# A change to a kernel

A Trainium2 kernel in raw Bass for eight cores. Each change is traced through the code before it is run; then its result is given, and at the end why.

## The inputs

From the reference program:

~~~python
kernel_name = 'mk_early_fusion_d4_tok_img1024_r4_436ead'
~~~

The reference program's inputs, by name, type and shape, before any split over the cores:

~~~text
x: float32 [4, 1, 512, 256]
txt: float32 [4, 32, 256]
L0_tok_W_qkv: float32 [256, 768]
L0_tok_b_qkv: float32 [768]
L0_tok_W_out: float32 [256, 256]
L0_tok_b_out: float32 [256]
L0_tok_ln_gamma: float32 [256]
L0_tok_ln_beta: float32 [256]
L0_attn_Wqkv: float32 [768, 256]
L0_attn_Wout: float32 [256, 256]
L0_attn_alpha: float32 [16, 8]
L0_attn_beta: float32 [16, 8]
L0_ffn_t_emb: float32 [4, 256]
L0_ffn_sw1: float32 [256, 512]
L0_ffn_sb1: float32 [512]
L0_ffn_sw3: float32 [256, 512]
L0_ffn_sb3: float32 [512]
L0_ffn_sw2: float32 [512, 256]
L0_ffn_sb2: float32 [256]
L0_ffn_w1: float32 [8, 256, 256]
L0_ffn_b1: float32 [8, 256]
L0_ffn_w2: float32 [8, 256, 256]
L0_ffn_b2: float32 [8, 256]
L1_attn_Wq: float32 [256, 256]
L1_attn_Wk: float32 [256, 256]
L1_attn_Wv: float32 [256, 256]
L1_attn_Wo: float32 [256, 256]
L1_ffn_enc_w: float32 [256, 512]
L1_ffn_enc_b: float32 [512]
L1_ffn_s2c_w: float32 [512, 64]
L1_ffn_s2c_b: float32 [64]
L1_ffn_r_w1: float32 [64, 64]
L1_ffn_r_b1: float32 [64]
L1_ffn_r_w2: float32 [64, 8]
L1_ffn_r_b2: float32 [8]
L1_ffn_e_w1: float32 [8, 64, 256]
L1_ffn_e_b1: float32 [8, 256]
L1_ffn_e_w2: float32 [8, 256, 64]
L1_ffn_e_b2: float32 [8, 64]
L1_ffn_c2s_w: float32 [64, 512]
L1_ffn_c2s_b: float32 [512]
L1_ffn_dec_w: float32 [512, 256]
L1_ffn_dec_b: float32 [256]
L1_ffn_ln_g: float32 [256]
L1_ffn_ln_b: float32 [256]
L2_attn_Wq: float32 [256, 1024]
L2_attn_Wk: float32 [256, 1024]
L2_attn_Wv: float32 [256, 1024]
L2_attn_Wr: float32 [1024, 256]
L2_ffn_ln1_g: float32 [256]
L2_ffn_ln1_b: float32 [256]
L2_ffn_Wqkv: float32 [256, 768]
L2_ffn_bqkv: float32 [768]
L2_ffn_Wo: float32 [256, 256]
L2_ffn_bo: float32 [256]
L2_ffn_ln2_g: float32 [256]
L2_ffn_ln2_b: float32 [256]
L2_ffn_gate_w: float32 [256, 8]
L2_ffn_W1: float32 [8, 256, 1024]
L2_ffn_b1: float32 [8, 1024]
L2_ffn_W2: float32 [8, 1024, 256]
L2_ffn_b2: float32 [8, 256]
L2_ffn_rW1: float32 [256, 1024]
L2_ffn_rb1: float32 [1024]
L2_ffn_rW2: float32 [1024, 256]
L2_ffn_rb2: float32 [256]
L2_ffn_coef_w: float32 [256, 2]
L2_ffn_coef_b: float32 [2]
L3_attn_ln_g: float32 [256]
L3_attn_ln_b: float32 [256]
L3_attn_w_qkv: float32 [768, 256]
L3_attn_b_qkv: float32 [768]
L3_attn_w_ent: float32 [1, 256]
L3_attn_b_ent: float32 [1]
L3_attn_w_out: float32 [256, 256]
L3_attn_b_out: float32 [256]
L3_ffn_w12: float32 [8, 1024, 256]
L3_ffn_w3: float32 [8, 256, 512]
L3_ffn_gate_w: float32 [8, 256]
~~~

## The kernel

This version passes the check below. Parts that the changes do not touch are left out, as marked.

~~~python
import concourse.bass as bass
from concourse import mybir
from contextlib import ExitStack, contextmanager
F32 = mybir.dt.float32
BF16 = mybir.dt.bfloat16
F32R = mybir.dt.float32r
ALU = mybir.AluOpType
ACT = mybir.ActivationFunctionType
AX = mybir.AxisListType
P = 128
B = 4
CORES = 8
S_IMG, S_TXT = 512, 32
T = S_IMG + S_TXT
# ... lines 15 to 22 left out
E = 8
# ... lines 24 to 39 left out
VECTORS = [
    ("zero", 4), ("eps5", 1), ("eps6", 1), ("eps5_5", 1), ("eps5_6", 1), ("root_half", 1), ("half", 1), ("minus_one", 1),
    ("tok_bq", 2), ("tok_bk", 2), ("tok_bo", 2), ("tok_g", 2), ("tok_b", 2),
    ("f0_sb1", 4), ("f0_sb3", 4), ("f0_sb2", 2), ("f0_b1", 16), ("f0_b2", 16),
    ("f1_enc", 4), ("f1_s2c", 1), ("f1_rb1", 1), ("f1_eb1", 16), ("f1_c2s", 4), ("f1_dec", 2),
    ("f1_g", 2), ("f1_b", 2),
    ("a2_g1", 2), ("a2_b1", 2), ("a2_bq", 2), ("a2_bk", 2), ("a2_bo", 2), ("a2_g2", 2), ("a2_b2", 2),
    ("f2_rb1", 8), ("f2_rb2", 2),
    ("a3_g", 2), ("a3_b", 2), ("a3_bq", 2), ("a3_bk", 2), ("a3_bo", 2),
# ... lines 49 to 55 stand in the diff
            ("own_k", P // 2), ("before", P), ("ones", P)]
TABLE = [("sizes", E * -(-T // SLOTS)), ("earlier", E * E), ("numbers", BLOCKS * E), ("place", 1), ("block_slots", BLOCKS),
         ("slots", BLOCKS * SLOTS)]
def columns(table):
    at, out = 0, {}
# ... lines 61 to 73 left out
def keep_busy(pe, env, bank, times):
    for _ in range(times):
        pe.matmul(env["ps"][:, bank, :], env["c16"]("ident"), env["filler"], start=True, stop=True)
# ... lines 77 to 82 left out
        def sem(name):
            s = scope_of_sems.enter_context(nc.semaphore(f"{label}_{name}"))
            numbers.append(s.num)
            return s
# ... lines 87 to 94 left out
        self.eng, self.sem, self.n = eng, sem, 0
# ... lines 96 to 99 left out
def layer_norm(nc, env, label, src, dst, n, eps, gamma=None, beta=None, add_to=None,
               prefetch=(), project=None, again=None):
    ps, vec = env["ps"], env["vec"]
    half = n // 2
    pieces = [(0, half), (half, n)]
    with stage(nc, label, clear=False) as (block, sb, sem):
# ... lines 106 to 119 left out
        mean_ready, centered, squared, var_ready, log_ready, rstd_ready, step = map(
            sem, ("mean_ready", "centered", "squared", "var_ready", "log_ready", "rstd_ready", "step"))
# ... lines 122 to 128 left out
        def _(pe):
            def projection(i, mc):
                a, b = pieces[i]
# ... lines 132 to 134 left out
            def mean(i):
                a, b = pieces[i]
# ... lines 137 to 142 left out
            def variance(i):
                a, b = pieces[i]
# ... lines 145 to 171 left out
        def _(act):
            act.preload_act_table_set("natural_log_exp_and_others")
            for i, (a, b) in enumerate(pieces):
# ... lines 175 to 177 left out
            for i in range(2):
                act.wait_ge(var_ready, i + 1)
                if again:
# ... lines 181 to 185 left out
                    if dst is dst2:
                        continue
# ... lines 188 to 193 left out
        def _(dve):
            chain = Chain(dve, step)
            def add(i, mc):
                a, b = pieces[i]
# ... lines 198 to 202 left out
                else:
                    t = scaled[:, KC * i + mc, :]
                    chain(dve.tensor_scalar(t, p, vec(bo, mc), factor, ALU.add, ALU.mult))
# ... lines 206 to 210 left out
            for i, (a, b) in enumerate(pieces):
# ... lines 212 to 219 left out
            for i, (a, b) in enumerate(pieces):
                if again:
                    dve.wait_ge(rstd2_ready, i + 1)
                    for c in range(KC):
                        v = dve.tensor_tensor(dst2[:, c, a:b], dst[:, c, a:b], rstd2[:, i, :], ALU.mult)
                        v.then_inc(centered_read, 1)
                    for c in range(KC):
                        dve.wait_ge(centered_read, KC * i + c + 1)
                        chain(dve.tensor_scalar(dst2[:, c, a:b], dst2[:, c, a:b], vec(gamma2, c), vec(beta2, c),
                                                ALU.mult, ALU.add))
                    if dst is dst2 or i == 0:
                        continue
                dve.wait_ge(rstd_ready, i + 1)
                for c in range(KC):
                    chain(dve.tensor_tensor(dst[:, c, a:b], dst[:, c, a:b], rstd[:, i, :], ALU.mult))
                    if gamma:
                        chain(dve.tensor_scalar(dst[:, c, a:b], dst[:, c, a:b], vec(gamma, c), vec(beta, c),
                                                ALU.mult, ALU.add))
                    if add_to is not None:
                        chain(dve.tensor_tensor(add_to[:, c, a:b], add_to[:, c, a:b], dst[:, c, a:b], ALU.add))
        if again and dst is not dst2:
            @block.gpsimd
            def _(pool):
                a, b = pieces[0]
                pool.wait_ge(centered_read, KC)
                pool.wait_ge(rstd_ready, 1)
                for c in range(KC):
                    pool.tensor_tensor(dst[:, c, a:b], dst[:, c, a:b], rstd[:, 0, :], ALU.mult).then_inc(pool_done, 1)
# ... lines 248 to 251 left out
    for k, step in enumerate(main):
# ... lines 253 to 257 left out
def attention_order(wide, poly, bias, heads, nch, nqch, parts, in_prob, in_smax):
# ... lines 259 to 261 left out
    def maxima(g, h):
        return [] if poly else [("smax", g, h + 1 - in_smax[t], t) for t in range(nqch) if (h + 1) % in_smax[t] == 0]
    def ahead(g):
        out = stacks(g, 0) + stacks(g, 1) + maxima(g, 0) + stacks(g, 2) + maxima(g, 1) + stacks(g, 3)
        return out + (maxima(g, 2) + [("mrow", g, 0)] + maxima(g, 3) if not poly else [])
    def sums(g, t, part):
        last = t == nch - 1 and part == parts[t] - 1
        return [("av", g, t, part)] + ([("ocopy", g)] if last else [])
    steps = []
    if wide:
        values = [("value", t, w) for w in range(2) for t in range(nch)]
        first = stacks(0, 0) + maxima(0, 0) + maxima(0, 1)
        steps += first[:2] + mixed(values, first[2:]) + [("mrow", 0, 0)]
        before, due = None, []
        for g in range(groups):
            probs = [("prob", g, t, h) for t in range(nch) for h in range(heads)]
# ... lines 278 to 283 left out
            for s in main:
                if s[0] != "prob":
                    steps.append(s)
                    continue
# ... lines 288 to 296 left out
        for part in range(parts[nch - 1]):
            steps += (due if part == 0 else []) + sums(*before, part)
        steps += [("project", 2), ("norm", groups - 1), ("project_more", 2)]
    else:
# ... lines 301 to 303 left out
        two = 2 * len(stacks(0, 0))
        steps += [("value", t, 0) for t in range(2)] + first[:two]
        steps += mixed(first[two:], [("value", t, 0) for t in range(2, nch)] +
                       ([] if bias else [("dense", side, 1) for side in sides]))
        deferred = [] if poly else [("mrow", 0, 2)]
        waiting, due, since, to_norm = [], [], 0, []
        for g in range(groups):
            probs = [("prob", g, t, h) for t in range(nch) for h in range(0, heads, in_prob[t])]
# ... lines 312 to 315 left out
            for s in main:
                if s[0] != "prob":
                    steps.append(s)
                    continue
                oldest = divmod(g * nch + s[2] - 2, nch)
# ... lines 321 to 326 left out
                if t == 0 and h == 1:
                    steps += deferred
                    deferred = [] if poly else [("mrow", g + 1, 2)]
                since += 1
                if waiting and since >= 2 and (t < nch - 1 or g + 1 == groups or nqch > 4 and not poly):
# ... lines 332 to 341 left out
    for s in steps:
        if s is None:
            continue
# ... lines 345 to 347 left out
def attention(nc, env, label, x, n, wqkv, out, causal=False, poly=False, bias=False, wide=False,
              bq="zero", bk="zero", bv=None, gate=None, exp_scale=1.0, own=False, prefetch=(), rounded=None, wo=None):
    ps, vec, c32, c16, row = env["ps"], env["vec"], env["c"], env["c16"], env["row"]
    heads = 2 if wide else 4
# ... lines 352 to 356 left out
    prob_bufs = 3
    mrows = P if bias else PART_ROWS
    krows = P if bias else MAX_ROW + MAX_PARTS
    m = n // 2 if own else n
    cut = m if m <= BANK else 256 if causal and not wide else n // 2
    toks, qtoks = windows(n), windows(m)
# ... lines 363 to 369 stand in the diff
        if side == "q" and own:
            return own_tokens(x[:, c, :])[:, a:b]
        return x[:, c, a:b]
    def q_pieces(t):
        a = q_start(t)
        return [(i, max(a, lo), hi) for i, (lo, hi) in enumerate([(0, cut), (cut, m)]) if hi > max(a, lo)]
    def key_end(t):
        return min(P * (t + 1) * n // m, n) if hard else n
    def q_start(t):
        return P * t * m // n if hard else 0
    in_prob = [max(k for k in ((1, 2, 4) if hard else (1,)) if k == 1 or k * (m - q_start(t)) <= BANK)
               for t in range(nch)]
    in_smax = [2 if hard and 2 * key_end(t) <= BANK else 1 for t in range(nqch)]
    steps = attention_order(wide, poly, bias, heads, nch, nqch, [len(q_pieces(t)) for t in range(nch)],
                            in_prob, in_smax)
    block_uses = [heads // k for k in in_prob]
    def probs_of(block_no, h=0):
        g, t = divmod(block_no, nch)
        return g * sum(block_uses) + sum(block_uses[:t]) + -(-h // in_prob[t])
    def columns_of(step):
        kind = step[0]
        if kind in ("dense", "stack"):
# ... lines 392 to 394 left out
        if kind == "prob":
# ... lines 396 to 398 left out
    for step in steps:
        if step[0] in UNPLACED:
            continue
# ... lines 402 to 405 left out
        before = {held_by[k] for k in range(first, first + count)} - {None}
# ... lines 407 to 409 left out
    def pieces_of(use, a, b):
        first, count, _, _ = place[use]
        w = (b - a) // count
        return [(first + i, a + i * w, a + i * w + w) for i in range(count)]
# ... lines 414 to 421 left out
    with stage(nc, label) as (block, sb, sem):
# ... lines 423 to 430 left out
        value = sb("value", [P, nch, NH, HD2 if wide else VW], F32)
        prob = sb("prob", [P, prob_bufs * heads, m], F32)
# ... lines 433 to 437 left out
        gates = sb("gates", [P, nch], F32)
        filled = [sem(f"filled{i}") for i in range(RING)]
        fixes_ready = sem("fixes_ready")
        set_up, prefetched = sem("set_up"), sem("prefetched")
        high_ready, low_ready = {s: sem(f"high_ready_{s}") for s in sides}, {s: sem(f"low_ready_{s}") for s in sides}
        pool_step, dve_step = sem("pool_step"), sem("dve_step")
        values_read, values_ready, gate_ready = sem("values_read"), sem("values_ready"), sem("gate_ready")
        maxes_taken = sem("maxes_taken")
# ... lines 446 to 452 stand in the diff
        last_reader = {("dense", s): low_ready[s] for s in sides}
        last_reader |= {("stack", "k"): k_read if wide else k_stacked,
                        ("stack", "q"): q_read if wide else q_stacked, "value": values_read,
                        "smax": maxes_taken, "mrow": mrows_ready, "prob": exps_ready, "norm": logs_ready}
        kind_of = {step[-1]: tuple(step[:2]) if step[0] in ("dense", "stack") else step[0]
                   for step in steps if step[0] not in UNPLACED}
        nth, seen = {}, {}
# ... lines 460 to 463 left out
        def q_by_act(g):
            return g == 0 and not wide and not poly
# ... lines 466 to 477 left out
        def mask_parts(pieces, window, stretch):
            start, lo = window
            zero, first, end = (int(k * stretch) for k in (start, start + lo, start + P))
            return [(bank, a, max(a, first), min(b, end), zero) for bank, a, b in pieces if max(a, first) < min(b, end)]
        def mask_into(pe, parts, mask, at):
            for bank, a, u, v, zero in parts:
                mm = pe.matmul(ps[:, bank, at + u - a:at + v - a], c16("ident"), mask[:, u - zero:v - zero],
# ... lines 485 to 493 left out
        def _(pe):
# ... lines 495 to 504 left out
            for no, step in enumerate(steps):
                kind, use = step[0], step[-1]
                if kind not in UNPLACED:
                    for earlier in place[use][3]:
                        if no < first_av and not bias and kind_of[earlier][0] == "dense":
                            keep_busy(pe, env, RING, 6 if nth[earlier] == KC else 3)
                        pe.wait_ge(last_reader[kind_of[earlier]], nth[earlier])
# ... lines 512 to 515 left out
                elif kind == "dense":
                    _, side, mc, _ = step
                    for bank, a, b in pieces_of(use, 0, across(side)):
                        if side == "b":
                            mm = pe.matmul(ps[:, bank, 0:b - a], env["alpha_beta"][0:24, mc * P:mc * P + P],
                                           c32("trig")[0:24, a:b], start=True, stop=True)
                            continue
# ... lines 523 to 527 left out
                elif kind == "value":
                    _, t, w, _ = step
                    a = toks[t][0]
# ... lines 531 to 536 left out
                elif kind == "stack":
# ... lines 538 to 543 left out
                    for bank, a, b in pieces_of(use, 0, across(side)):
                        if wide:
# ... lines 546 to 549 left out
                            continue
# ... lines 551 to 559 left out
                elif kind == "smax":
                    _, g, h0, t, _ = step
                    a = qtoks[t][0]
# ... lines 563 to 566 left out
                        if g < (1 if paired else 2) and h0 == 0:
                            pe.wait_ge(set_up, g + 2)
                            if wide:
                                pe.wait_ge(fixes_ready, g + 1)
                    last = key_end(t)
# ... lines 572 to 578 stand in the diff
                                          start=True, stop=False, skip_group_check=True)
                            mm = pe.matmul(ps[:, bank, at:at + v - u], qst2[g % 2][0:mrows, h, a:a + P],
                                           kst2[g % k_bufs][0:mrows, stack_of(h), u:v], start=not wide,
                                           stop=not to_mask, skip_group_check=True)
                        if to_mask:
                            mm = mask_into(pe, to_mask, mask_q, at)
                    mm.then_inc(ready(use)[0], 1)
                elif kind == "mrow":
                    _, g, h, _ = step
                    pe.wait_ge(mparts_ready, g * pairs + h // 2 + 1)
                    for i in range(min(heads, 2)):
                        out16 = ps[:, place[use][0] + i, :].bitcast(BF16)
                        for t, (a, lo) in enumerate(qtoks):
                            mm = pe.transpose(out16[MAX_ROW:MAX_ROW + MAX_PARTS, a + lo:a + P],
                                              mparts[g % 2][lo:P, t, h + i, :], c16("ident")[lo:P, lo:P])
                    mm.then_inc(ready(use)[0], 1)
                elif kind == "prob":
                    _, g, t, h0, _ = step
                    a = toks[t][0]
                    if t == 0:
                        if poly:
                            pe.wait_ge(*k_ready(g, h0))
                            pe.wait_ge(q_stacked, g * heads + h0 + 1)
                        else:
                            pe.wait_ge(mrows_ready, g * pairs + h0 // 2 + 1)
                    k = PART_ROWS if poly else krows
                    first = q_start(t)
# ... lines 606 to 612 stand in the diff
                                          start=True, stop=False, skip_group_check=True)
                            mm = pe.matmul(ps[:, bank, at:at + v - u], kst2[g % k_bufs][0:k, stack_of(h), a:a + P],
                                           qst2[g % 2][0:k, h, u:v], start=not wide, stop=not to_mask,
                                           skip_group_check=True)
                        if to_mask:
                            mm = mask_into(pe, to_mask, mask_k, at)
                    mm.then_inc(ready(use)[0], 1)
                elif kind == "av":
                    _, g, t, part = step
                    lo = toks[t][1]
                    block_no = g * nch + t
# ... lines 624 to 630 stand in the diff
                    start, stop = t == 0, t == nch - 1
                    i, u, v = q_pieces(t)[part]
                    o = u - (cut if i else 0)
                    for h in range(heads):
                        mm = pe.matmul(ps[sum_rows * h:sum_rows * h + sum_rows, sum_bank(g, i), o:o + v - u],
                                       value[lo:P, t, g * heads + h, :],
                                       prob[lo:P, (block_no % prob_bufs) * heads + h, u:v], start=start, stop=stop,
# ... lines 638 to 640 left out
                elif kind == "norm":
                    _, g, _ = step
                    pe.wait_ge(sums_copied, g + 1)
                    if wide:
                        pe.wait_ge(summed, (g + 1) * (nch - 1) * heads)
                    for bank, a, b in pieces_of(use, 0, m):
                        if wide:
                            for h in range(heads):
                                mm = pe.matmul(ps[HD2 * h:HD2 * h + HD2, bank, 0:b - a], c32("mean")[:, 0:HD2],
                                               ksum[:, g % 2, h, a:b], start=True, stop=True, skip_group_check=True)
                            continue
                        mm = pe.matmul(ps[:, bank, 0:b - a], c32("sum_rows"),
# ... lines 653 to 655 left out
        def _(act):
            for step in steps:
                kind, use = step[0], step[-1]
                if kind == "dense":
                    _, side, mc, _ = step
                    act.wait_ge(*ready(use))
                    b = vec({"q": bq, "k": bk, "b": "zero"}[side], mc)
                    act.activation(cut_up(use, high[side][:, mc, :]), over(use, 0, P, across(side)), ACT.Identity, bias=b)\
                        .then_inc(high_ready[side], 1)
                elif kind == "value" and values_by_act:
                    _, t, w, _ = step
                    lo = toks[t][1]
# ... lines 668 to 672 left out
                elif kind == "value" and gate:
                    _, t, w, _ = step
                    lo = toks[t][1]
# ... lines 676 to 699 left out
                elif kind == "prob":
                    _, g, t, h, _ = step
                    lo = toks[t][1]
                    block_no = g * nch + t
                    if gate and block_no == 0 and h == 0:
                        act.preload_act_table_set("natural_log_exp_and_others")
                    act.wait_ge(*ready(use))
                    if block_no >= prob_bufs and h == 0:
                        act.wait_ge(probs_used, block_no - prob_bufs + 1)
                        if wide:
                            g0, t0 = divmod(block_no - prob_bufs, nch)
                            act.wait_ge(summed, (g0 * (nch - 1) + max(t0, 1)) * heads)
                    dst = prob[lo:P, (block_no % prob_bufs) * heads + h, :]
                    func = ACT.Square if poly else ACT.Exp
                    args = {"scale": exp_scale}
                    if poly:
# ... lines 716 to 720 left out
                    else:
                        at = (block_no % prob_bufs) * heads + h
                        dst = prob[lo:P, at:at + k, a:b]
                        src = ps[lo:P, place[use][0], 0:k * (b - a)].rearrange("p (k w) -> p k w", k=k)
                    act.activation(dst, src, func, **args)\
                        .then_inc(exps_ready, 1)
                elif kind == "ocopy":
                    g = step[1]
                    act.wait_ge(probs_used, (g + 1) * nch)
# ... lines 730 to 749 left out
                elif kind == "norm":
# ... lines 751 to 754 left out
                    act.activation(cut_up(use, inv[:, :]), over(use, 0, P, m), ACT.Ln,
                                   bias=vec("eps6" if poly else "zero"), scale=float(D) if wide else 1.0)\
# ... lines 757 to 760 left out
        def _(pool):
# ... lines 762 to 770 left out
            for i in range(2):
# ... lines 772 to 775 left out
                elif bias:
                    for h in range(heads):
                        chain(pool.tensor_copy(kst[i][64:128, h, :], c32("trig_k")[64:128, :]))
                    pool.sem_inc(set_up, 1)
                elif not poly and i == 0:
                    pool.memset(kst[i][MAX_ROW:MAX_ROW + MAX_PARTS, :, :].bitcast(F32), 1.0).then_inc(set_up, 1)
                else:
                    continue
                pool.wait_ge(set_up, i + 2)
            for g in range(1, groups if paired else 0):
                if not poly:
# ... lines 787 to 792 left out
                    pool.wait_ge(*k_ready(g, h))
            if rounded:
                tables, tables_loaded = rounded
                for dst, src in tables:
                    pool.dma_start(dst, src).then_inc(tables_loaded, 16)
# ... lines 798 to 813 stand in the diff
                elif kind == "norm":
                    g = step[1]
                    pool.wait_ge(inv_ready, g + 1)
                    pool.tensor_tensor(out[:, g, 0:m], osum[:, g % 2, :], inv[:, :], ALU.mult).then_inc(normalised, 1)
        @block.vector
        def _(dve):
# ... lines 820 to 823 left out
                    v = dve.tensor_copy(dst, src)
                v.then_inc(k_stacked, 1)
            if wide:
                for i in range(2):
                    for h in range(heads):
# ... lines 829 to 834 stand in the diff
                kind, use = step[0], step[-1]
                if kind == "dense":
                    _, side, mc, _ = step
                    dve.wait_ge(high_ready[side], mc + 1)
                    dve.scalar_tensor_tensor(out=cut_up(use, low[side][:, mc, :]), in0=over(use, 0, P, across(side)),
                                             scalar=vec({"q": bq, "k": bk, "b": "zero"}[side], mc),
# ... lines 841 to 844 left out
                elif kind == "value" and not values_by_act:
                    _, t, w, _ = step
                    lo = toks[t][1]
# ... lines 848 to 859 left out
                    if gate:
# ... lines 861 to 863 left out
                        dve.tensor_scalar(dst, dst, gates[lo:P, t:t + 1], None, ALU.mult).then_inc(values_ready, 1)
# ... lines 865 to 885 left out
                elif kind == "stack" and step[1] == "q" and not (q_by_act(step[2]) and not paired):
# ... lines 887 to 889 left out
                    if q_by_act(g):
                        continue
                    rows = P if bias else PART_ROWS
                    dve.wait_ge(*ready(use))
                    dve.tensor_copy(cut_up(use, qst[g % 2][0:rows, h, :]), over(use, 0, rows, m)).then_inc(q_stacked, 1)
                elif kind == "smax":
                    _, g, h, t, _ = step
                    lo = qtoks[t][1]
# ... lines 898 to 903 stand in the diff
                        src, axis = ps[lo:P, place[use][0], 0:k * b].rearrange("p (k w) -> p k w", k=k), AX.X
                    dve.tensor_reduce(maxes[lo:P, t, h:h + k], src, op=ALU.max, axis=axis)\
                        .then_inc(maxes_taken, 1)
                    if t == nqch - 1 and h % 2:
                        dve.wait_ge(maxes_taken, nth[use])
                        k = slice(h + 1 - min(heads, 2), h + 1)
                        highs, lows = (mparts[g % 2][:, :, k, part] for part in range(MAX_PARTS))
                        chain(dve.tensor_scalar(highs, maxes[:, :, k], -1.0, None, ALU.mult))
                        dve.scalar_tensor_tensor(out=lows, in0=maxes[:, :, k], scalar=vec("minus_one"), in1=highs,
                                                 op0=ALU.mult, op1=ALU.subtract).then_inc(mparts_ready, 1)
                elif kind == "prob" and poly:
                    _, g, t, h, _ = step
                    a, lo = toks[t]
                    block_no = g * nch + t
                    dve.wait_ge(exps_ready, probs_of(block_no, h + 1))
                    at, k = (block_no % prob_bufs) * heads + h, in_prob[t]
                    of_heads = prob[lo:P, at:at + k, :]
                    later, here = of_heads[:, :, a + P:n], of_heads[:, :, a + lo:a + P]
                    if t < nch - 1:
                        dve.tensor_scalar(later, later, 0.5, None, ALU.add)
                    keep = c32("keep_k")[lo:P, lo:P].unsqueeze(1).to_broadcast([P - lo, k, P - lo])
                    dve.scalar_tensor_tensor(out=here, in0=here, scalar=vec("half")[lo:P], in1=keep,
                                             op0=ALU.add, op1=ALU.mult).then_inc(masked, 1)
    return projected_at
def hash_ffn(nc, env, label, x, h, w):
    ps, vec = env["ps"], env["vec"]
# ... lines 930 to 932 left out
    pieces = [(0, half), (half, n)]
# ... lines 934 to 940 left out
        lo, hi = sorted((3 * e % E, (3 * e + 3) % E))
        return t[:, c, :].rearrange("p (j r) -> p r j", r=E)[:, lo:hi + 1:hi - lo, :]
    with stage(nc, label) as (block, sb, sem):
# ... lines 944 to 953 left out
        silu_ready, gated_ready, hidden_ready, step = map(sem, ("silu_ready", "gated_ready", "hidden_ready", "step"))
# ... lines 955 to 960 left out
        def _(pe):
            for use, (kind, k) in enumerate(steps):
# ... lines 963 to 965 left out
                if kind in "ab":
                    m = w["f0_sw1"] if kind == "a" else w["f0_sw3"]
                    for i, (a, b) in enumerate(pieces):
# ... lines 969 to 971 left out
                elif kind == "c":
                    pe.wait_ge(gated_ready, fc)
                    for i, (a, b) in enumerate(pieces):
# ... lines 975 to 1014 left out
        def _(dve):
            chain = Chain(dve, step)
            for use, (kind, k) in enumerate(steps):
                s = use % slots
                src = ps[:, 2 * s:2 * s + 2, 0:half]
                if kind == "b":
                    dve.wait_ge(filled[s], use // slots + 1)
                    dve.wait_ge(silu_ready, k + 1)
                    dve.scalar_tensor_tensor(out=gated[:, k, :].rearrange("p (i w) -> p i w", i=2), in0=src,
                                             scalar=vec("f0_sb3", k),
                                             in1=silu[:, k, :].rearrange("p (i w) -> p i w", i=2),
                                             op0=ALU.add, op1=ALU.mult).then_inc(gated_ready, 1)
                    dve.wait_ge(gated_ready, k + 1)
                    dve.sem_inc(freed[s], 1)
                elif kind == "c":
                    dve.wait_ge(filled[s], use // slots + 1)
                    chain(dve.tensor_scalar(tmp[:, :].rearrange("p (i w) -> p i w", i=2), src, vec("f0_sb2", k), 0.5,
                                            ALU.add, ALU.mult))
                    dve.sem_inc(freed[s], 1)
                    chain(dve.tensor_tensor(h[:, k, :], h[:, k, :], tmp[:, :], ALU.add))
                elif kind == "d":
                    dve.wait_ge(filled[s], use // slots + 1)
                    for mc in range(KC):
                        t3 = tmp[:, 0:2 * per].rearrange("p (r j) -> p r j", r=2)
                        chain(dve.tensor_scalar(tmp[:, 0:2 * per], ps[:, 2 * s + mc, 0:2 * per],
                                                vec("f0_b2", 2 * k + mc), 0.25, ALU.add, ALU.mult))
# ... lines 1041 to 1043 left out
    ps, vec = env["ps"], env["vec"]
# ... lines 1045 to 1077 left out
def moe(nc, env, label, x, xrows, route_x, route_rows, route_b, w1, w2, hidden_chunks, outw, func,
        loaded, finish, b1=None, b2=None, gated=False, n=T):
    ps, vec, c32, row = env["ps"], env["vec"], env["c"], env["row"]
    ni = -(-n // BANK)
    half = n // ni
    toks = chunks(n)
    nt = len(toks)
# ... lines 1085 to 1105 left out
        at = 1 + early
# ... lines 1107 to 1112 left out
    with stage(nc, label) as (block, sb, sem):
# ... lines 1114 to 1165 left out
        def _(pool):
            for e in range(ne):
                for raw, parts, high_ready_w, done in ((w1b, w1_parts, w1_high_ready, w1_split),
                                                       (w2b, w2_parts, w2_high_ready, w2_split)):
                    if e == 0 and raw is w1b:
                        continue
# ... lines 1172 to 1181 left out
        def _(pe):
# ... lines 1183 to 1196 left out
            for use, (kind, e, f) in enumerate(steps):
# ... lines 1198 to 1200 left out
                if kind == "logit":
                    for t, (a, rows) in enumerate(toks):
# ... lines 1203 to 1206 left out
                elif kind == "turn":
                    keep_busy(pe, env, ni * s, 8 if gated else 14)
                    pe.wait_ge(comb_ready, 1)
                    for t, (a, rows) in enumerate(toks):
                        i = a // BANK
                        mm = pe.transpose(ps[0:9, ni * s + i, a - i * BANK:a - i * BANK + rows], comb[0:rows, t, :],
                                          c32("ident")[0:rows, 0:rows])
                elif kind == "spread":
# ... lines 1215 to 1217 left out
                    for i in range(ni):
                        mm = pe.matmul(ps[:, ni * s + i, 0:half], c32("pick")[0:9, e * P:e * P + P],
# ... lines 1220 to 1316 left out
        def _(dve):
# ... lines 1318 to 1341 left out
            for t, (a, rows) in enumerate(toks):
# ... lines 1343 to 1354 left out
            def pick_first(dst, of, best):
                chain(dve.tensor_tensor(key[:, :, :], of, over_experts(best), ALU.is_equal))
                for t in range(nt):
                    chain(dve.tensor_tensor(key[:, t, :], key[:, t, :], row("falling"), ALU.mult))
# ... lines 1359 to 1361 left out
            chain(dve.scalar_tensor_tensor(out=chosen[:, :, :], in0=pick1[:, :, :], scalar=-1e30, in1=lg,
                                           op0=ALU.mult, op1=ALU.add))
# ... lines 1364 to 1367 left out
            chain(dve.tensor_tensor(weight[:, :, :], weight[:, :, :], pick1[:, :, :], ALU.mult))
            chain(dve.tensor_reduce(total[:, :, :], weight[:, :, :], op=ALU.add, axis=AX.X))
            chain(dve.reciprocal(inv[:, :, :], total[:, :, :]))
            chain(dve.tensor_tensor(comb[:, :, 0:E], weight[:, :, :], over_experts(inv), ALU.mult))
            dve.sem_inc(comb_ready, 1)
            for use, (kind, e, f) in enumerate(steps):
                s = use % slots
                no = e * hidden_chunks + f
                if kind != ("up2" if gated else "up"):
                    continue
# ... lines 1378 to 1380 left out
                if gated:
                    g = gate_act[:, no % hid_bufs, :]
                    dve.wait_ge(filled[s], use // slots + 1)
                    dve.tensor_tensor(buf.rearrange("p (i w) -> p i w", i=ni), ps[:, ni * s:ni * s + ni, 0:half],
                                      g.rearrange("p (i w) -> p i w", i=ni), ALU.mult).then_inc(product_ready, 1)
# ... lines 1386 to 1388 left out
                dve.tensor_tensor(buf, buf, weights, ALU.mult).then_inc(weighted, 1)
# ... lines 1390 to 1396 left out
def top1_experts(nc, env, label, x, h, res, buffers, experts_up, experts_down):
    ps, vec, c32, c16, row = env["ps"], env["vec"], env["c"], env["c16"], env["row"]
    w_route, w1, w2, table = buffers
    toks = chunks(T)
    nt = len(toks)
# ... lines 1402 to 1411 left out
    with stage(nc, label) as (block, sb, sem):
# ... lines 1413 to 1421 left out
        earlier = sb("earlier", [P, E, E], F32)
# ... lines 1423 to 1439 left out
        (logits_made, x_turned, x_high_ready, x_split, differences_ready, exps_ready, picked, ranked, index_ready,
         per_token_ready, turned, rows_ready, rows_spread, spread_ready, dense_up, dense_act, dense_down, dense_added,
         slots_ready, span_gathered, span_read, up_half, act_half, down_done, y_ready, y_high_ready,
         y_split, from_ready, scattered, step) = map(sem, (
             "logits_made", "x_turned", "x_high_ready", "x_split", "differences_ready", "exps_ready", "picked",
# ... lines 1445 to 1453 left out
        def x_banks(part):
            out = []
            for t in range(0, nt, 2):
                rows, k = toks[t][1], min(2, nt - t)
# ... lines 1458 to 1495 left out
        def _(pe):
# ... lines 1497 to 1504 left out
            for t, (a, rows) in enumerate(toks):
# ... lines 1506 to 1509 left out
            for t, (a, rows) in enumerate(toks):
                for c in range(KC):
                    at = D * (t % 2) + c * P
                    mm = pe.transpose(ps[0:rows, x_bank + t // 2, at:at + P], x[:, c, a:a + rows], c32("ident"))
# ... lines 1514 to 1518 left out
            for t in range(nt):
                for u in range(t + 1):
                    rows = toks[u][1]
                    mm = pe.matmul(ps[:, logit_bank, rank_at + 16 * t:rank_at + 16 * t + E],
                                   c16("before" if u == t else "ones")[0:rows, :], pick16[0:rows, u, :],
                                   start=(u == 0), stop=(u == t), skip_group_check=True)
            for u in range(nt):
                rows = toks[u][1]
                mm = pe.matmul(ps[:, logit_bank, count_at:count_at + E], c16("ones")[0:rows, :], pick16[0:rows, u, :],
# ... lines 1528 to 1533 left out
            for t, (a, rows) in enumerate(toks):
                bank, at = acc + a // BANK, a % BANK
                mm = pe.transpose(ps[0:3, bank, at:at + rows], per_token[0:rows, t, :], c32("ident")[0:rows, 0:rows])
# ... lines 1537 to 1539 left out
            for k in range(3):
                if k == 2:
                    pe.wait_ge(spread_ready, 1)
                for i in range(2):
                    mm = pe.matmul(ps[:, acc + 2 * ((k + 1) % 2) + i, 0:half], c32("pick")[0:3, k * P:k * P + P],
# ... lines 1545 to 1555 left out
            for g in range(spans):
                pe.wait_ge(slots_ready, nt * (g + 1))
                for mc in range(KC):
# ... lines 1559 to 1561 left out
                    for t, (a, rows) in enumerate(toks):
# ... lines 1563 to 1613 left out
        def _(act):
# ... lines 1615 to 1619 left out
            act.activation(coef[:, :, :], coef[:, :, :], ACT.Exp).then_inc(exps_ready, 1)
# ... lines 1621 to 1659 left out
        def _(dve):
# ... lines 1661 to 1670 left out
            tail = toks[-1][1]
# ... lines 1672 to 1680 left out
            chain(dve.tensor_tensor(key[:, :, :], key[:, :, :], of_tokens(row("falling").unsqueeze(1), E), ALU.mult))
# ... lines 1682 to 1693 left out
            chain(dve.tensor_tensor(earlier[:, :, :], blocks[:, 0:1, :].to_broadcast([P, E, E]),
                                    table("earlier").rearrange("p (e k) -> p e k", e=E), ALU.mult))
            chain(dve.tensor_reduce(begin[:, 0, :].unsqueeze(2), earlier[:, :, :], op=ALU.add, axis=AX.X))
# ... lines 1697 to 1700 left out
            dve.tensor_scalar(index[:, :], expert[:, :, 0], float(P), table("place")[:, 0:1], ALU.mult, ALU.add)\
                .then_inc(index_ready, 1)
            chain(dve.tensor_scalar(begin_slot[:, :, :], begin[:, :, :], float(SLOTS), None, ALU.mult))
# ... lines 1704 to 1706 left out
            chain(dve.tensor_tensor(rank[:, :, :], rank[:, :, :], pick[:, :, :], ALU.mult))
            chain(dve.tensor_reduce(per_token[:, :, 0:1], rank[:, :, :], op=ALU.add, axis=AX.X))
            dve.wait_ge(exps_ready, 1)
# ... lines 1710 to 1713 left out
            chain(dve.tensor_tensor(per_token[:, :, 1:2], coef[:, :, 1:2], cinv[:, :, :], ALU.mult))
            chain(dve.tensor_tensor(cinv[:, :, :], coef[:, :, 0:1], cinv[:, :, :], ALU.mult))
            chain(dve.tensor_tensor(per_token[:, :, 2:3], inv[:, :, :], cinv[:, :, :], ALU.mult))
            dve.sem_inc(per_token_ready, 1)
            for g in range(spans):
                if g >= 2:
                    dve.wait_ge(span_gathered, KC * (g - 1))
                for t, (a, rows) in enumerate(toks):
# ... lines 1722 to 1725 left out
            for mc in range(KC):
                chain(dve.scalar_tensor_tensor(
                    out=two(part[:, :]), in0=ps[:, acc + 2 * mc:acc + 2 * mc + 2, 0:half],
                    scalar=vec("f2_rb2", mc), in1=two(spread[:, 1, :]), op0=ALU.add, op1=ALU.mult))
# ... lines 1730 to 1746 left out
            for mc in range(KC):
                chain(dve.tensor_tensor(two(part[:, :]), ps[:, acc + 2 * mc:acc + 2 * mc + 2, 0:half],
                                        two(spread[:, 2, :]), ALU.mult))
                chain(dve.tensor_tensor(h[:, mc, :], h[:, mc, :], part[:, :], ALU.add))
def build(nc, a):
# ... lines 1752 to 1755 left out
    with ExitStack() as scope:
# ... lines 1757 to 1759 left out
        ps = scope.enter_context(nc.psum_tensor("banks", [P, 8, BANK], F32))
# ... lines 1761 to 1778 left out
        def c16(name):
            return consts16[:, c16_at[name][0]:c16_at[name][0] + c16_at[name][1]]
# ... lines 1781 to 1786 left out
        env = {"ps": ps, "vec": vec, "row": row, "c": c, "c16": c16, "pick_parts": pick_parts, "alpha_beta": ab,
# ... lines 1788 to 1809 left out
        def small_attention(label, x, n, bo="zero", factor=None, **kw):
# ... lines 1811 to 1829 left out
        with ExitStack() as scope2:
            project = small_attention("a1", xa, T, causal=True, poly=True, exp_scale=HD ** -0.5,
# ... lines 1832 to 1854 left out
        with ExitStack() as scope2:
# ... lines 1856 to 1863 left out
            layer_norm(nc, env, "ln_a2", h, xa, T, "eps5", project=(o, wr, NH // 2, "zero", None, bank),
                       again=(xb, 1e-5, "eps5_5", "a2_g1", "a2_b1"))
        def expert_inputs(stack, label, width, n):
            route = stack.enter_context(nc.sbuf_tensor(f"{label}_route_sb", [P, KC, n], F32))
            first = stack.enter_context(nc.sbuf_tensor(f"{label}_w1_sb", [P, 2, KC, width], F32))
# ... lines 1869 to 1904 left out
def kernel(**inputs):
# ... lines 1906 to 1924 left out
    vectors = {
        "zero": np.zeros((P, 4), f32), "eps5": np.full((P, 1), 1e-5, f32), "eps6": np.full((P, 1), 1e-6, f32),
# ... lines 1927 to 1953 left out
    omega = (f32(10000.0) ** (f32(-2.0) * np.arange(HD // 2, dtype=f32) / f32(HD))).astype(np.float64)
    angle = omega[:, None] * np.arange(T)[None]
    cos, sin = np.cos(angle).astype(f32), np.sin(angle).astype(f32)
# ... lines 1957 to 1961 left out
    for at, part in TRIG_PARTS:
        trig_k[at:at + HD] = (key_high, keys - key_high)[part]
    trig_k[MAX_ROW:MAX_ROW + MAX_PARTS] = 1
    fix_k, fix_q = np.zeros((P, T), f32), np.zeros((P, T), f32)
    for t in range(1, 5):
        fix_k[HD2 + t - 1, P * t:P * t + P] = 1
        fix_q[HD2 + t - 1, :P * t] = -50.0 * 8
    def places_of(n, side):
        return np.arange(n) ^ (FLIP - 1 if side else 0)
    consts = {"mean": np.full((P, P), 1 / D, f32), "ident": eye, "sum_rows": sum_rows,
              "pick": pick.reshape(P, -1), "fix_k": fix_k, "fix_q": fix_q}
# ... lines 1973 to 1976 left out
        for at, part in order:
# ... lines 1978 to 1981 left out
    def tables16(side):
        at, at2 = places_of(P, side), places_of(2 * P, side)
        above = (at[None] > at[:, None]).astype(f32)
        own_q = (at2[None] > at2[::PER_BATCH, None]).astype(f32)
        own_k = (at[:, None] > at[None, ::PER_BATCH]).astype(f32)
        tables = {"ident": eye, "hard_q": above * f32(-1e30), "hard_k": above.T * f32(-1e30),
                  "soft_q": above * f32(-400), "soft_k": above.T * f32(-400),
                  "own_q": own_q * f32(-1e30), "own_k": own_k * f32(-1e30),
                  "before": np.triu(np.ones((P, P), f32), 1), "ones": np.ones((P, P), f32)}
        return np.concatenate([tables[k] for k, _ in CONSTS16], 1).astype(bf)
# ... lines 1992 to 1998 stand in the diff
    def vectors_of(side):
        b1, b2 = (by_partition(hash_experts(i[k], side)) for k in ("L0_ffn_b1", "L0_ffn_b2"))
        return np.concatenate([{**vectors, "f0_b1": b1, "f0_b2": b2}[k] for k, _ in VECTORS], 1)
    al, be = i["L0_attn_alpha"], i["L0_attn_beta"]
# ... lines 2003 to 2010 left out
    one_row = {"sizes": np.tile(SLOTS * np.arange(nt, dtype=f32), E), "earlier": np.tril(np.ones((E, E), f32), -1).ravel(),
# ... lines 2012 to 2065 left out
~~~

## The check

Each version is built for the chip and then run in the instruction-level simulator with its race detector on. The run must end, and the outputs must be finite and agree with the reference within bounds. A version can fail by a data race, a semaphore race, a deadlock, NaN or inf, wrong values, a read of memory that it has not written, or a refusal by the build. The simulator fills memory that was never written with NaN and refuses most reads of bytes that still belong to an earlier tile.

## Change 1, to the kernel above

~~~diff
--- before.py
+++ after.py
@@ -49,7 +49,7 @@
 ]
 ROWS = [("tok_bv", D), ("a2_bv", D), ("a3_bv", D), ("f1_rb2", E), ("f2_coefb", 2), ("a3_ent", 1), ("falling", E)]
 CONSTS = [("mean", P), ("ident", P), ("sum_rows", P), ("pick", 9 * P), ("trig", T), ("trig_k", T),
-          ("fix_k", T), ("fix_q", T), ("keep_k", P)]
+          ("fix_k", T), ("fix_q", T), ("keep_k", P), ("soft_keep", P)]
 PAIR_PARTS = ((0, 0), (32, 1), (64, 0))
 STACKS = {"p": (PAIR_PARTS, PART_ROWS), "k": (K_PARTS, PART_ROWS), "q": (Q_PARTS, P), "b": (BIAS_PARTS, P)}
 CONSTS16 = [("ident", P), ("hard_q", P), ("hard_k", P), ("soft_q", P), ("soft_k", P), ("own_q", 2 * P),
@@ -363,7 +363,7 @@
     nch, nqch = len(toks), len(qtoks)
     hard = causal and not wide
     kind16 = "own" if own else "soft" if wide else "hard"
-    mask_q, mask_k = c16(f"{kind16}_q"), c16(f"{kind16}_k")
+    mask_q, mask_k = c16(f"{kind16}_q"), None if wide else c16(f"{kind16}_k")
     def across(side):
         return m if side == "q" else n
     def tokens_of(side, c, a, b):
@@ -446,7 +446,7 @@
         k_stacked_ahead = sem("k_stacked_ahead")
         k_high, q_high, k_stacked, q_stacked = sem("k_high"), sem("q_high"), sem("k_stacked"), sem("q_stacked")
         mparts_ready, mrows_ready = sem("mparts_ready"), sem("mrows_ready")
-        exps_ready, masked = sem("exps_ready"), sem("masked")
+        exps_ready, masked, scores_masked = sem("exps_ready"), sem("masked"), sem("scores_masked")
         probs_used, sums_copied = sem("probs_used"), sem("sums_copied")
         summed, k_read, q_read = sem("summed"), sem("k_read"), sem("q_read")
         logs_ready, inv_ready, normalised = sem("logs_ready"), sem("inv_ready"), sem("normalised")
@@ -572,7 +572,7 @@
                     for h in range(h0, h0 + in_smax[t]):
                         at = 0 if in_smax[t] == 1 else (h - h0) * last
                         pieces = pieces_of(use, 0, last)
-                        to_mask = mask_parts(pieces, qtoks[t], n / m) if hard or wide else []
+                        to_mask = mask_parts(pieces, qtoks[t], n / m) if hard else []
                         for bank, u, v in pieces:
                             if wide:
                                 pe.matmul(ps[:, bank, 0:v - u], qst[g % 2][:, h, a:a + P], kst[g % 2][:, h, u:v],
@@ -606,7 +606,7 @@
                     for h in range(h0, h0 + in_prob[t]):
                         at = 0 if in_prob[t] == 1 else (h - h0) * (m - first)
                         pieces = pieces_of(use, first, m)
-                        to_mask = mask_parts(pieces, toks[t], m / n) if (hard and not poly) or wide else []
+                        to_mask = mask_parts(pieces, toks[t], m / n) if hard and not poly else []
                         for bank, u, v in pieces:
                             if wide:
                                 pe.matmul(ps[:, bank, 0:v - u], kst[g % 2][:, h, a:a + P], qst[g % 2][:, h, u:v],
@@ -624,7 +624,7 @@
                     if part == 0:
                         if block_no == 0:
                             pe.wait_ge(values_ready if gate else values_read, nch * (2 if wide else 1))
-                        pe.wait_ge(masked if poly else exps_ready, probs_of(block_no + 1))
+                        pe.wait_ge(masked if poly or wide else exps_ready, probs_of(block_no + 1))
                         earlier = g - (2 if cut == m else 1)
                         if t == 0 and earlier >= 0:
                             pe.wait_ge(sums_copied, earlier + 1)
@@ -798,16 +798,21 @@
                 pool.wait_ge(tables_loaded, 16 * len(tables))
             for step in steps:
                 kind = step[0]
-                if kind == "prob" and wide and step[2]:
+                if kind == "prob" and wide:
                     _, g, t, h, _ = step
-                    lo = toks[t][1]
+                    a, lo = toks[t]
                     block_no = g * nch + t
                     pool.wait_ge(exps_ready, probs_of(block_no, h + 1))
+                    earlier = (g * (nch - 1) + max(t - 1, 0)) * heads + (h if t else 0)
+                    if earlier:
+                        pool.wait_ge(summed, earlier)
+                    here = prob[lo:P, block_no % prob_bufs * heads + h, a + lo:a + P]
+                    pool.tensor_tensor(here, here, c32("soft_keep")[lo:P, lo:P], ALU.mult).then_inc(masked, 1)
+                    if t == 0:
+                        continue
+                    pool.wait_ge(masked, probs_of(block_no, h + 1))
                     if t == 1 and g >= 2 and h == 0:
                         pool.wait_ge(logs_ready, g - 1)
-                    earlier = (g * (nch - 1) + t - 1) * heads + h
-                    if earlier:
-                        pool.wait_ge(summed, earlier)
                     so_far = ksum[lo:P, g % 2, h, :] if t > 1 else prob[:, (block_no - 1) % prob_bufs * heads + h, :]
                     pool.tensor_tensor(ksum[lo:P, g % 2, h, :], so_far,
                                        prob[lo:P, block_no % prob_bufs * heads + h, :], ALU.add).then_inc(summed, 1)
@@ -829,6 +834,7 @@
                         dve.tensor_copy(kst2[i][64:96, h, :], c32("fix_k")[64:96, :])
                         v = dve.tensor_copy(qst2[i][64:96, h, :], c32("fix_q")[64:96, :])
                     v.then_inc(fixes_ready, 1)
+            n_masked = 0
             for no, step in enumerate(steps):
                 if no == next(k for k, s in enumerate(steps) if s[0] != "dense"):
                     dve.wait_ge(set_up, 1)
@@ -898,6 +904,13 @@
                     b = key_end(t)
                     dve.wait_ge(*ready(use))
                     k = in_smax[t]
+                    if wide:
+                        for bank, u0, u, v, zero in mask_parts(pieces_of(use, 0, b), qtoks[t], 1):
+                            here = ps[lo:P, bank, u - u0:v - u0]
+                            n_masked += 1
+                            dve.tensor_tensor(here, here, mask_q[lo:P, u - zero:v - zero], ALU.add)\
+                                .then_inc(scores_masked, 1)
+                        dve.wait_ge(scores_masked, n_masked)
                     if k == 1:
                         src, axis = over(use, lo, P, b), AX.XY
                     else:
@@ -1992,7 +2005,8 @@
     def tables32(side):
         at, places = places_of(P, side), places_of(T, side)
         tables = {**consts, "trig": trig[:, places], "trig_k": trig_k[:, places],
-                  "keep_k": (at[None] >= at[:, None]).astype(f32)}
+                  "keep_k": (at[None] >= at[:, None]).astype(f32),
+                  "soft_keep": np.where(at[None] >= at[:, None], 1.0, np.exp(-50.0)).astype(f32)}
         return np.concatenate([tables[k] for k, _ in CONSTS], 1)
     def hash_experts(w, side):
         return w[(E // 2 - np.arange(E)) % E] if side else w
~~~

### Trace

1. Hunks in order.
 - `CONSTS` gains `("soft_keep", P)` at its end.
 - `mask_k` becomes None when wide.
 - A semaphore `scores_masked` is added.
 - PE "smax": `to_mask` only if `hard`.
 - PE "prob": `to_mask` only if `hard and not poly`.
 - PE "av": waits on `masked` also when wide.
 - Pool: every wide "prob" step, t = 0 included, multiplies the diagonal square of `prob` by `soft_keep` and increments `masked`. It then waits on `masked` before the `ksum` add.
 - DVE: counter `n_masked`. In wide "smax", `mask_q` is added in PSUM, `scores_masked` is incremented and waited on before the reduction.
 - `tables32` gains the `soft_keep` table.

2. Does PE still close its accumulation groups when wide? `hard = causal and not wide`, so `to_mask` is []. The wide pair is a matmul with `start=True, stop=False`, then one with `start=not wide` (False) and `stop=not to_mask` (True). `mm` is the second of these and carries the increment. `mask_into` is then never called with `mask_k` None. Closed.

3. Do the DVE mask columns land properly? Take the wide stage with n = m = T = 544, nch = 5 and windows (0,0), (128,0), (256,0), (384,0), (416,96), consistent with `windows` giving (start, lo). `key_end` is 544 for wide, in two banks of 272: pieces (bank0, 0, 272), (bank1, 272, 544).
 - t = 0: [0,128) in bank0, `mask_q[0:128, 0:128]`.
 - t = 2: the stretch [256,384) crosses 272, giving two parts: [256,272) at bank0 columns 256:272 with mask 0:16, and [272,384) at bank1 columns 0:112 with mask 16:128.
 - t = 4: zero = 416, stretch [512,544), bank1 columns 240:272, rows 96:128, `mask_q[96:128, 96:128]`.

 The tuple order `(bank, a, u, v, zero)` matches the unpacking. Rows below lo are not masked, but the reduction reads `over(use, lo, P, b)` only.

4. Are these DVE operands legal? One input is in PSUM, the other is a bf16 SBUF tile, and the output is fp32 in PSUM. The Trainium skill's PSUM page allows one PSUM tensor input per VectorE instruction and 4-byte writes to PSUM. There is only one SBUF tensor input, so the two-quadrant hang condition does not arise.

5. Can the reduction read stale PSUM, or PE overwrite too soon? With one part, `n_masked` goes 0 to 1 and the wait is for 1. For t = 2 two increments arrive and the wait is for both. Only DVE increments `scores_masked` and only DVE waits on it, always at the full total, so no other increment can meet the wait. PE reuses the banks after `last_reader["smax"]`, `maxes_taken`, which comes from the reduction after that wait. DVE begins only after `dve.wait_ge(*ready(use))`, which follows the last PE matmul of the use. No bank conflict shows.

6. Is the `masked` count right? When wide, `in_prob` is 1 and `heads` is 2, so `probs_of(block_no, h + 1)` is 2·block_no + h + 1. Pool increments once per prob step.
 - Block 0, h = 0: value 1. h = 1: value 2. PE "av" of block 0 waits for `probs_of(1)` = 2.
 - Block 7 (g = 1, t = 2), h = 1: value 16. PE waits for 16.
 - Last block of group 3, if there are four groups (block 19): value 40, wait 40.

 The DVE branch that increments `masked` is guarded by `poly`, so in a wide non-poly stage Pool is the only source.

7. Does Pool's write race with ACT, PE or its own add? Pool waits `exps_ready` for this very head, so the ACT write is done. PE reads `prob` only after `masked`, which follows that exp.
 For the add at t = 1, `so_far` is the tile of t = 0 and the other input is the tile of t = 1. The wait `masked >= probs_of(block_no, h + 1)` covers both, since the t = 0 increments are among the counted ones. The Trainium skill's GPSIMD page says consecutive Pool instructions are not a barrier between cores. Here the semaphore wait stands between them.

8. Can ACT overwrite a buffer still being multiplied? For block 3, ACT waits `probs_used >= 1`, that is, PE's "av" of block 0, which waited on both masks. It also waits `summed` for (0·4 + max(0,1))·2 = 2, the adds that read block 0. For block 7, reusing block 4 (g0 = 0, t0 = 4), it waits 4·2 = 8 adds. Both readers are covered.

9. Is the `earlier` count right after its move? t = 0: g·4·2 + 0, all adds of former groups. t = 1, h = 0: g·8 + 0. t = 1, h = 1: g·8 + 1. t = 4, h = 1: g·8 + 3·2 + 1 = g·8 + 7. These are the adds already issued in Pool's own order, so the waits can be met.

10. Can the new PE-on-Pool dependence close a cycle? PE's "av" waits on Pool's earlier "prob" steps. Pool may first sit at `norm` on `inv_ready`, but ACT and PE take that norm step in the same list order, and PE's norm needs `sums_copied` and `summed` from earlier steps. The `logs_ready, g - 1` wait sits after the t = 1, h = 0 multiply and needs only the norm of group g − 2. Each wait points back in the list. The setup loop on `k_ready` runs only if `paired`, whose definition is left out. The wide path uses its own stack branch.

11. Are the values equal to the former ones? `soft_k` was −400 where at[key row] > at[query column]. `soft_keep` is exp(−50) exactly there, 1 elsewhere. `fix_q = -50.0 * 8` shows the scale 1/8, and −400/8 = −50. The square's rows are `lo:P` and columns `a + lo:a + P`, for t = 4 queries 512..543 against keys 512..543. Other future keys are held down by `fix_k`/`fix_q`, unchanged.

12. Can the unmasked exp overflow? The row maximum is still taken over masked scores, so it is at least s − 400 for each masked s. The scaled exponent is thus at most about 50, and exp(50) is about 5e21, finite in fp32. Times exp(−50), about 1.9e-22, it is in normal range. `ksum` and "av" both read after the multiply, so numerator and denominator agree.

13. Who fills `soft_keep`? `tables32` concatenates by `CONSTS`, so the host array grows by the 128 columns the declaration adds. The load and its waits are left out. The name lies last and 512 bytes per partition is small growth. One more semaphore per attention stage is also small.

14. Weighing: no fault was found. The riskiest new access is Pool's in-place multiply followed by the `ksum` add, closed by `pool.wait_ge(masked, probs_of(block_no, h + 1))` and, for PE, by the `masked` wait. The remaining doubt is left-out space and load lines. The forecast is that the version passes.

Verdict before the run: it passes the check (chance of passing: 88 in 100).

### Result

The version passed the check. It also gave the right result on a Trainium2 chip.

## Why change 1 passed

A near version failed with a data race:

~~~text
RaceCondition: Serialization hazard (Pool instruction with Q7 core 6 reading SBUF partitions 96-111 then Pool instruction with Q7 core 0 reading SBUF partitions 96-111): the earlier instruction is Pool instruction #114 and engine Pool is only synchronized with Pool instructions through #113 when the current instruction issues; two Q7 cores both reading, or both writing, the same 16 SBUF partitions at the same time can corrupt data and hang the Pool engine (seen on trn2 hardware). Make the Pool engine wait for the earlier instruction's completion before it issues the current one.
Earlier instruction:
[cut]
~~~

From that version to this one:

~~~diff
--- before.py
+++ after.py
@@ -804,4 +804,7 @@
                     block_no = g * nch + t
                     pool.wait_ge(exps_ready, probs_of(block_no, h + 1))
+                    earlier = (g * (nch - 1) + max(t - 1, 0)) * heads + (h if t else 0)
+                    if earlier:
+                        pool.wait_ge(summed, earlier)
                     here = prob[lo:P, block_no % prob_bufs * heads + h, a + lo:a + P]
                     pool.tensor_tensor(here, here, c32("soft_keep")[lo:P, lo:P], ALU.mult).then_inc(masked, 1)
@@ -811,7 +814,4 @@
                     if t == 1 and g >= 2 and h == 0:
                         pool.wait_ge(logs_ready, g - 1)
-                    earlier = (g * (nch - 1) + t - 1) * heads + h
-                    if earlier:
-                        pool.wait_ge(summed, earlier)
                     so_far = ksum[lo:P, g % 2, h, :] if t > 1 else prob[:, (block_no - 1) % prob_bufs * heads + h, :]
                     pool.tensor_tensor(ksum[lo:P, g % 2, h, :], so_far,
~~~

The easiest place to break was the multiply at t = 4. With T = 544 the last window is (416, 96), so lo = 96. The multiply on `prob[lo:P, ...]` therefore starts at partition 96, where Q7 core 0 serves partitions 96-111. The adds of t = 1 to 3 start at partition 0, so core 6 serves those partitions.

The near version made the multiply after only `pool.wait_ge(exps_ready, ...)` and put the `summed` wait later, before the add. Its message names core 6 reading partitions 96-111 in Pool #114, then core 0 reading them, with Pool synchronized only through #113. The pair is likely the t = 3, h = 1 add and the t = 4, h = 0 multiply; the cut message does not name them.

Here `pool.wait_ge(summed, earlier)` stands before the multiply. At t = 4, h = 0 it asks for (4g + 3)·2 = 8g + 6, which includes the t = 3, h = 1 add. At t = 0 of a later group it asks for 8g, so the partition-96 adds of the group before are complete as well.

The rule comes from the message: two cores both reading, or both writing, the same 16 partitions need a completion wait. The GPSIMD page adds that consecutive Pool instructions are no barrier.

The trace in hindsight. The forecast was right, but only partly for the deciding reason. Step 9 computed the right totals, yet used them only to show "the waits can be met"; no step asked why the wait precedes the multiply, or which core serves partition 96. Step 7 applied the barrier warning to multiply-then-add alone.

False step: 14, "The riskiest new access is Pool's in-place multiply followed by the `ksum` add, closed by" the `masked` wait. The diff between the versions leaves that wait alone, and the near version still raced; the `summed` wait, 8g + 6 at t = 4, h = 0, is the deciding line.

Step 13 rested on left-out load lines, and only the last example of step 6 on an assumed four groups; its count holds for any number. The pass settles step 13's doubt about space and loading.

To carry over. When a Pool instruction is put in front of an existing one and its slice may start at another partition (here lo = 96 after 0), check that a wait for the previous Pool instruction's completion stands before the new instruction too, even if the two use different data.
